# A change to a kernel

A Trainium2 kernel in raw Bass. Each change is traced through the code before it is run; then its result is given, and at the end why.

## The inputs

From the reference program:

~~~python
kernel_name = 'mk_seq_preln_d2_jaxref_r8_7a4823'
~~~

The reference program's inputs, by name, type and shape:

~~~text
L0_attn_x: float32 [32, 256, 128]
L0_attn_wq: float32 [128, 128]
L0_attn_bq: float32 [128]
L0_attn_wk: float32 [128, 128]
L0_attn_bk: float32 [128]
L0_attn_wv: float32 [128, 128]
L0_attn_bv: float32 [128]
L0_attn_wo: float32 [128, 128]
L0_attn_bo: float32 [128]
L0_ffn_ln1_w: float32 [128]
L0_ffn_c_attn_w: float32 [128, 384]
L0_ffn_c_proj_w: float32 [128, 128]
L0_ffn_ln2_w: float32 [128]
L0_ffn_router_w: float32 [128, 8]
L0_ffn_w1: float32 [128, 2048]
L0_ffn_w2: float32 [2048, 128]
L1_attn_ln_g: float32 [128]
L1_attn_ln_b: float32 [128]
L1_attn_W_in: float32 [512, 128]
L1_attn_conv_w: float32 [256, 4]
L1_attn_conv_b: float32 [256]
L1_attn_W_x: float32 [40, 256]
L1_attn_W_dt: float32 [256, 8]
L1_attn_dt_bias: float32 [256]
L1_attn_A_log: float32 [256, 16]
L1_attn_D: float32 [256]
L1_attn_W_out: float32 [128, 256]
L1_ffn_router_weight: float32 [16, 128]
L1_ffn_router_bias: float32 [16]
L1_ffn_gate_up_proj: float32 [16, 128, 256]
L1_ffn_gate_up_bias: float32 [16, 256]
L1_ffn_down_proj: float32 [16, 128, 128]
L1_ffn_down_bias: float32 [16, 128]
~~~

## The kernel

This version passes the check below. Parts that the changes do not touch are left out, as marked.

~~~python
from contextlib import ExitStack
import concourse.bass as bass
from concourse import mybir
ALU = mybir.AluOpType
ACT = mybir.ActivationFunctionType
AX = mybir.AxisListType
F32 = mybir.dt.float32
F32R = mybir.dt.float32r
BF16 = mybir.dt.bfloat16
U32 = mybir.dt.uint32
P = 128
C = 128
H = 16
HD = C // H
S = 256
NSEQ = 2
T = NSEQ * S
# ... lines 18 to 28 left out
DIN = 256
ND = DIN // P
# ... lines 31 to 36 left out
        self.sem, self.per, self.seen = sem, per, 0
    def at(self, it, k):
        assert 0 <= k <= self.per
        return self.sem, it * self.per + k
def steps_of(a, b):
    def front(step, *args):
        if a is not None:
            step(a, *args)
    def back(step, *args):
        if b is not None:
            step(b, *args)
    return front, back
class Steps(Signal):
    def begin(self):
        self.seen = 0
    def note(self, ins):
        self.seen += 1
        assert self.seen <= self.per, "more steps than declared"
        ins.then_inc(self.sem, 1)
    def now(self, it):
        return self.at(it, self.seen)
    def end(self):
        assert self.seen == self.per, self.seen
class Ring:
# ... lines 61 to 69 left out
    def buf(self, use):
        return self.bufs[self.where[use][0]]
    def sem_full(self, use):
        return self.full[self.where[use][0]]
    def sem_free(self, use):
        return self.free[self.where[use][0]]
    def emptied(self, it, use):
        b, k = self.where[use]
        return self.free[b], it * self.per[b] + k
    def filled(self, it, use):
        b = self.where[use][0]
        return self.full[b], it * self.per_full[b] + self.rank[use]
    def released(self, it, use):
        b, k = self.where[use]
        return self.free[b], it * self.per[b] + k + 1
INPUTS = [
    "x", "wqT", "wqsT", "wkT", "wksT", "wvT", "woT", "qk_bias", "bv", "bo", "cos", "sin",
    "ln1", "c_attn", "c_proj", "ln2", "router0", "w1", "w2",
    "ln_g", "ln_b", "WinT", "conv_w", "conv_b", "WxT", "WdtT", "dt_bias", "A_log", "D", "WoutT",
# ... lines 89 to 95 stand in the diff
STACK_DMAS = sum(len(at) for at in STACK_AT.values())
W_READY = 15
SCORES_AT = [[6, 7], [8, 9], [10, 11], [12, 13], [14, 15]] + [[]] * (2 * NCH - 5)
OUT_AT, NEXT_AT = 5, 10
ATTEND_AT = [[2], [3], [4], [5, 6], [7], [8], [9], [10], [11], [12], [13], [14], [15]] + [[]] * (E1 - 13)
OUT1_AT = 13
DVE_CHUNKS = range(1, 2 * NCH, 2)
def normalised(steps):
    turned = {5: (0, 0), H // 2 + 1: (0, 1), H // 2 + 5: (1, 0)}
    return [turned[n] for n in steps if n in turned]
def attention_uses(a):
    up = [("q", a), ("k", a)]
    smax = [[("max", a, s, g) for g in range(6)] for s in range(NSEQ)]
    probs = [[("st", a, s, g) for g in range(H // 2)] for s in range(NSEQ)]
    vt = [[("vT", a, s, half) for half in range(2)] for s in range(NSEQ)]
    return (up + smax[0] + smax[1][:2] + [("mT", a, 0)] + smax[1][2:] + [("mT", a, 1)]
            + probs[0][:6] + [vt[0][0]] + probs[0][6:] + probs[1][:2] + [vt[0][1]] + probs[1][2:6]
            + [vt[1][0]] + probs[1][6:] + [vt[1][1]])
def build_program(nc, inp, out, pairs):
# ... lines 115 to 117 left out
    with ctx:
# ... lines 119 to 122 left out
        def signal(name, per):
            return Signal(sem(name), per)
# ... lines 125 to 134 left out
        conv_w, conv_b = sb("conv_w", [P, ND, NC]), sb("conv_b", [P, ND])
        wx = sb("wx", [P, ND, 2 * NS + NDT])
        wdt = sb("wdt", [2 * NS + NDT, DIN])
        dt_bias, skip = sb("dt_bias", [P, ND]), sb("skip", [P, ND])
        decay = sb("decay", [P, ND, NS])
        wout = sb("wout", [P, ND, C])
# ... lines 141 to 164 left out
        upad = sb("upad", [P, ND * NSEQ, NC - 1 + S])
        u = sb("u", [P, ND, T])
        dt = sb("dt", [P, ND, T])
        y = sb("y", [P, ND, 2, T])
# ... lines 169 to 180 left out
        sp_x, sp_e = dbu[:, 0, :], dbu[:, 1, :]
# ... lines 182 to 201 left out
        ps_bc = ctx.enter_context(nc.psum_tensor("ps_bc", [P, 2 * T], F32))
# ... lines 203 to 212 left out
        bb = ring("bb", [ps_bb[:, :]],
                  ["xfT", "router0"] + [("down0", e) for e in range(E0)] + ["ynT", "dbc"] + [("B", n) for n in range(NS)]
                  + ["out", "yhT", "router1", "gT", "bias"] + [("down1", e) for e in range(E1)])
        bc = ring("bc", [ps_bc[:, :]],
# ... lines 217 to 222 left out
        chunks = [(g, d) for g in range(NCH) for d in range(ND)]
# ... lines 224 to 226 left out
        act_ready = signal("act_ready", E1)
# ... lines 228 to 230 left out
        x_loaded = signal("x_loaded", 16)
        var_a, rstd_s_a, norm_a = signal("var_a", 4), signal("rstd_s_a", 4), signal("norm_a", 4)
        var_b, rstd_s_b, norm_b = signal("var_b", 3), signal("rstd_s_b", 3), signal("norm_b", 3)
        qk_ready = signal("qk_ready", 2)
        p1_ready = signal("p1_ready", 4)
        rest_ready = signal("rest_ready", 2)
        p2_ready, p3_ready = signal("p2_ready", 4), signal("p3_ready", 4)
        parts_out = signal("parts_out", 2 * PART_DMAS * 16)
        stacked = signal("stacked", 2 * STACK_DMAS * 16)
        m1_ready = signal("m1_ready", 4)
        max_out = signal("max_out", 4 * 16)
        max_in = [signal(f"max_in{s}", 2 * 16) for s in range(NSEQ)]
        xbias_ready = signal("xbias_ready", 1)
        acc0_ready = signal("acc0_ready", 1)
        xf_ready, xfl_ready, logits_ready = signal("xf_ready", 1), signal("xfl_ready", 1), signal("logits_ready", 1)
        ex0_ready = signal("ex0_ready", 1)
# ... lines 247 to 253 stand in the diff
        lg1_ready, ex1_ready, g1_ready = signal("lg1_ready", 1), signal("ex1_ready", 1), signal("g1_ready", 1)
        gate_ready, tanh_ready = signal("gate_ready", E1), signal("tanh_ready", E1)
        halved, acc_added = signal("halved", 1), signal("acc_added", E1)
        out_stored = signal("out_stored", 16)
        dve_a = Steps(sem("dve_a"), STEPS_DVE_A)
        dve_b = Steps(sem("dve_b"), STEPS_DVE_B)
        act_steps = Steps(sem("act_steps"), STEPS_ACT)
        raw_w1, raw_gu = da, (dbu, hst)
        W_RAW = [
            (raw_w1[:].rearrange("p a b -> p (a b)"), inp["w1"]),
            (raw_gu[0][:].rearrange("p a (e n) -> p (a e) n", n=2 * F1),
             inp["gate_up"][0:E1 // 2].rearrange("e h n -> h e n")),
            (raw_gu[1][:].rearrange("p a (e n) -> p (a e) n", n=2 * F1),
             inp["gate_up"][E1 // 2:E1].rearrange("e h n -> h e n")),
            (tmp[:, 0:P], inp["mask_qk"]), (tmp[:, P:2 * P], inp["mask_kq"]), (ident[:, :], inp["ident"]), (tmp[0:NPART * 2 * NS, 2 * P:2 * P + 2 * NS], inp["pick"]),
            (decay[:, :, :], inp["A_log"].rearrange("(d p) n -> p d n", p=P)),
        ]
        W_REST = [
# ... lines 272 to 284 left out
            (dt_bias[:, :], inp["dt_bias"]),
# ... lines 286 to 296 left out
        def _(sp):
# ... lines 298 to 303 left out
            def front(it, load_next):
                split = counted(*(part.at(it, 2 * a + w + 1) for a in range(2)
                                  for part in (p1_ready, p2_ready, p3_ready) for w in range(2)))
                copied = counted(*(parts_out.at(it, 16 * PART_DMAS * (a + 1)) for a in range(2)))
                maxima = counted(*(sc.released(it, ("mT", a, s)) for a in range(2) for s in range(NSEQ)))
                max_copied = counted(*(max_out.at(it, 16 * (n + 1)) for n in range(2 * NSEQ)))
                xin_read = counted(norm_a.at(it, 1), xbias_ready.at(it, 1))
                for a in range(2):
                    for i in range(NPART):
                        for w in range(2):
                            sp.wait_ge(*split[(a * NPART + i) * 2 + w])
                            for at in PARTS_AT[w][i]:
                                sp.dma_start(part_dram[w, at].rearrange("d h t -> h d t"), parts[:, w, i, :])\
                                  .then_inc(parts_out.sem, 16)
                    sp.wait_ge(*copied[a])
                    for n in range(len(STACK_AT[0])):
                        rows = slice(2 * n * HD, min(2 * (n + 1) * HD, KS))
                        blocks = (rows.stop - rows.start) // HD
                        for w, dst in enumerate((qs, ks)):
                            at = STACK_AT[w][n]
                            sp.dma_start(dst[rows, :, :].rearrange("r h t -> r (h t)"),
                                         part_dram[w, at:at + blocks].rearrange("b d h t -> (b d) (h t)"))\
                              .then_inc(stacked.sem, 16)
                    if a == 0 and load_next:
                        for mark in xin_read:
                            sp.wait_ge(*mark)
                        sp.dma_start(xin[:, :, :], x_dram[it + 1]).then_inc(x_loaded.sem, 16)
                    for s in range(NSEQ):
                        cols = slice(s * S, (s + 1) * S)
                        sp.wait_ge(*maxima[NSEQ * a + s])
                        sp.dma_start(max_dram[:, :, cols].rearrange("i h t -> h i t"), mparts[:, :, cols])\
                          .then_inc(max_out.sem, 16)
                        sp.wait_ge(*max_copied[NSEQ * a + s])
                        sp.dma_start(qs[KS:KM, :, cols], max_dram[:, :, cols]).then_inc(max_in[s].sem, 16)
            def back(it):
                finished, = counted(acc_added.at(it, E1))
                sp.wait_ge(*finished)
                sp.dma_start(out_dram[it], acc[:, :, :]).then_inc(out_stored.sem, 16)
# ... lines 342 to 353 left out
        def _(pe):
# ... lines 355 to 363 left out
            def qk(it, a):
                pe.wait_ge(*am.released(it, ("xT", a)))
# ... lines 366 to 383 left out
            def max_pass(it, a, s, g):
# ... lines 385 to 397 left out
            def max_turn(it, a, s):
                use = ("mT", a, s)
                pe.wait_ge(*sc.emptied(it, use))
                for g in (4, 5):
                    pe.wait_ge(*sc.released(it, ("max", a, s, g)))
# ... lines 403 to 423 left out
            def values(it, a, s, g):
# ... lines 425 to 429 left out
                if s == 0 and g == 0:
                    pe.wait_ge(*am.released(it, ("v", a)))
                pe.wait_ge(*sc.released(it, use))
# ... lines 433 to 441 left out
                last.then_inc(pr.sem_free(use), 1)
            def values_turn(it, a, s, half):
                use = ("vT", a, s, half)
                pe.wait_ge(*am.released(it, (("pv", s, half), a)))
# ... lines 446 to 451 left out
            def out_turn(it, a):
                pe.wait_ge(*sc.released(it, ("vT", a, NSEQ - 1, 1)))
                pe.wait_ge(*am.emptied(it, ("oT", a)))
                turn(xn, am.buf(("oT", a))).then_inc(am.sem_full(("oT", a)), 1)
            def out_project(it, a):
                pe.wait_ge(*am.released(it, ("oT", a)))
# ... lines 458 to 483 left out
            def up(it, e):
# ... lines 485 to 487 left out
                pe.wait_ge(*bc.emptied(it, use))
                for f in range(2):
                    dst = bc.buf(use)[:, f * T:(f + 1) * T]
# ... lines 491 to 494 left out
                last.then_inc(bc.sem_full(use), 1)
            def down0(it, e):
                use = ("down0", e)
                pe.wait_ge(*bc.released(it, ("up", e)))
# ... lines 499 to 506 left out
            def project_in(it, use, lo):
                if use == "u":
                    pe.wait_ge(*bb.released(it, "ynT"))
                pe.wait_ge(*bc.emptied(it, use))
                for d in range(ND):
                    last = mm(bc.buf(use)[:, d * T:(d + 1) * T], win[:, lo + d * P:lo + (d + 1) * P], ynT[:, :],
                              start=True, stop=True)
                last.then_inc(bc.sem_full(use), 1)
            def project_x(it):
                pe.wait_ge(*u_ready.at(it, 1))
                pe.wait_ge(*bb.emptied(it, "dbc"))
                for d in range(ND):
                    last = mm(bb.buf("dbc")[0:2 * NS + NDT, :], wx[:, d, :], u[:, d, :], start=(d == 0), stop=(d == ND - 1))
                last.then_inc(bb.sem_full("dbc"), 1)
            def project_dt(it):
                pe.wait_ge(*b1_ready.at(it, 1))
                pe.wait_ge(*bc.emptied(it, "dt"))
                for d in range(ND):
                    last = mm(bc.buf("dt")[:, d * T:(d + 1) * T], wdt[2 * NS:2 * NS + NDT, d * P:(d + 1) * P],
                              dtin[2 * NS:2 * NS + NDT, :], start=True, stop=True)
                last.then_inc(bc.sem_full("dt"), 1)
# ... lines 528 to 538 left out
            def spread_c(it, g):
                pe.wait_ge(*bc.emptied(it, ("C", g)))
                if g >= 1:
                    pe.wait_ge(*hsr.filled(it, (g - 1, ND - 1)))
                for j in range(2):
                    last = spread(bc.buf(("C", g))[:, j * T:(j + 1) * T], NS + 2 * g + j)
                last.then_inc(bc.sem_full(("C", g)), 1)
            def project_out(it):
                pe.wait_ge(*y_ready.at(it, 1))
                pe.wait_ge(*bb.emptied(it, "out"))
                for t in range(NT):
                    for d in range(ND):
                        last = mm(bb.buf("out")[:, t * P:(t + 1) * P], y[:, d, 0, t * P:(t + 1) * P], wout[:, d, :],
                                  start=(d == 0), stop=(d == ND - 1))
                last.then_inc(bb.sem_full("out"), 1)
            def gate_up(it, e):
# ... lines 555 to 557 left out
                pe.wait_ge(*bc.emptied(it, use))
                for f in range(2):
                    dst = bc.buf(use)[:, f * T:(f + 1) * T]
# ... lines 561 to 564 left out
                last.then_inc(bc.sem_full(use), 1)
            def gate_bias(it):
# ... lines 567 to 571 left out
                pe.wait_ge(*bb.released(it, "gT"))
                pe.wait_ge(*bb.emptied(it, "bias"))
                for t in range(NT):
                    last = mm(bb.buf("bias")[:, t * P:(t + 1) * P], gT[:, t * P:(t + 1) * P], down_bias[:, :],
                              start=True, stop=True)
                last.then_inc(bb.sem_full("bias"), 1)
# ... lines 578 to 585 left out
            def together(a, b):
# ... lines 587 to 592 left out
                for e in range(E0):
                    if e + 1 < E0:
                        back(up, e + 1)
                    back(down0, e)
                    if e == 0:
                        front(v, 0)
                    if e >= E0 - 2:
                        front(max_pass, 0, 0, e - (E0 - 2))
                for g in (2, 3, 4, 5):
                    front(max_pass, 0, 0, g)
                back(nb_turn, "ynT", norm_b, 1)
                front(max_pass, 0, 1, 0)
                back(project_in, "u", 0)
                back(project_in, "z", DIN)
                front(max_pass, 0, 1, 1)
                front(max_turn, 0, 0)
                back(project_x)
# ... lines 610 to 621 stand in the diff
                    if d == 0 and g >= 1:
                        back(spread_c, g)
                    if d == 0 and g + 1 < NCH:
                        back(spread_b, g + 1)
                    for n in SCORES_AT[c]:
                        front(attend, 0, n // (H // 2), n % (H // 2))
                    if c == OUT_AT - 1:
                        front(values_turn, 0, NSEQ - 1, 1)
                    if c == OUT_AT:
                        front(out_turn, 0)
                    if c == OUT_AT + 1:
                        front(out_project, 0)
                    if c == NEXT_AT:
                        front(x_turn, 1)
                        front(qk, 1)
                        front(v, 1)
                for g in range(4):
                    front(max_pass, 1, 0, g)
                back(project_out)
                front(max_pass, 1, 0, 4)
                back(nb_turn, "yhT", norm_b, 2)
                front(max_pass, 1, 0, 5)
                back(route, "router1", yhf_ready, router1, E1)
                for g in range(2):
                    front(max_pass, 1, 1, g)
                back(gate_up, 0)
                front(max_turn, 1, 0)
                for g in (2, 3):
                    front(max_pass, 1, 1, g)
                back(gate_bias)
                for g in (4, 5):
                    front(max_pass, 1, 1, g)
# ... lines 654 to 677 left out
        def _(dve):
            V = nc.vector
            def statistics(it, k, steps, src, stats, mv, ve, var):
                for t in range(NT):
                    last = V.bn_stats(stats[:, t, :], src[:, t, :])
                steps.note(last)
                dve.wait_ge(*steps.now(it))
# ... lines 685 to 687 left out
                steps.note(last)
                dve.wait_ge(*steps.now(it))
                V.tensor_scalar(ve[:, :], mv[:, :, 1], EPS, None, ALU.add).then_inc(var.sem, 1)
            def apply(it, k, src, dst, mv, rstd, rstd_s, norm):
                dve.wait_ge(*rstd_s.at(it, k + 1))
                for t in range(NT):
                    last = V.tensor_scalar(dst[:, t, :], src[:, t, :], mv[:, t, 0:1], rstd[:, t:t + 1],
                                           ALU.subtract, ALU.mult)
# ... lines 696 to 700 left out
            def stats_b(it, k, src):
                statistics(it, k, dve_b, src, st_b, mv_b, ve_b, var_b)
            def apply_b(it, k, src, dst):
                apply(it, k, src, dst, mv_b, rstd_b, rstd_s_b, norm_b)
            def rope(it):
                for k, (which, dst) in enumerate((("q", qf), ("k", kf))):
                    use = (which, 0)
                    dve.wait_ge(*sc.filled(it, use))
                    if k == 1:
                        dve.wait_ge(*qk_ready.at(it, 1))
                    for lo, col, table, to in ((0, 2 * k, cos, t1), (T, 2 * k + 1, sin, t2)):
                        last = V.scalar_tensor_tensor(
# ... lines 713 to 716 left out
                            op0=ALU.add, op1=ALU.mult)
                    last.then_inc(sc.sem_free(use), 1)
                    dve.wait_ge(*sc.released(it, use))
                    V.tensor_tensor(dst, t1, t2, ALU.add).then_inc(qk_ready.sem, 1)
            def rests(it, a):
                for k, (which, dst) in enumerate((("q", qf), ("k", kf))):
                    dve.wait_ge(*p1_ready.at(it, 2 * a + k + 1))
                    if a == 0:
                        V.tensor_tensor(dst, dst, parts[:, k, 0, :], ALU.subtract).then_inc(rest_ready.sem, 1)
                    else:
                        V.tensor_tensor(dst, sc.buf((which, 1))[:, 0:T], parts[:, k, 0, :], ALU.subtract)\
                            .then_inc(sc.sem_free((which, 1)), 1)
            def take_values(it, a):
                use = ("v", a)
                dve.wait_ge(*am.filled(it, use))
                for t in range(NT):
                    v = am.buf(use)[:, t * P:(t + 1) * P].rearrange("p (h d) -> p h d", d=HD)
                    to = vaug[:, t, 0:H * (HD + 1)].rearrange("p (h d) -> p h d", d=HD + 1)[:, :, 0:HD]
                    if a == 0:
                        last = V.tensor_tensor(to, v,
                                               bv[:, :].rearrange("p (h d) -> p h d", d=HD), ALU.add)
                    else:
                        last = V.tensor_copy(to, v)
                last.then_inc(am.sem_free(use), 1)
            def maximum(it, a, s, g):
                use = ("max", a, s, g)
                dve.wait_ge(*sc.filled(it, use))
                qt, h0, n = (1, 4 * g, S) if g < 4 else (0, 8 * (g - 4), P)
                V.tensor_reduce(mx[:, 2 * s + qt, h0:h0 + 2 * T // n], sc.buf(use).rearrange("p (h k) -> p h k", k=n),
                                AX.X, ALU.max, negate=True).then_inc(sc.sem_free(use), 1)
            def second_part(it, a, s):
                use = ("mT", a, s)
                dve.wait_ge(*sc.filled(it, use))
                dve.wait_ge(*m1_ready.at(it, NSEQ * a + s + 1))
                cols = slice(s * S, (s + 1) * S)
                V.tensor_tensor(mparts[:, 1, cols], sc.buf(use)[0:H, 0:S], mparts[:, 0, cols], ALU.subtract)\
                    .then_inc(sc.sem_free(use), 1)
            def normalise(it, a, s, half):
                use = ("vT", a, s, half)
                dve.wait_ge(*sc.filled(it, use))
                pv = sc.buf(use)[:, 0:4 * P].rearrange("p (t h d) -> p t h d", t=2, d=STRIP)
                dve_a.note(V.reciprocal(recip[:, :, :], pv[:, :, :, HD]))
                dve.wait_ge(*dve_a.now(it))
                cols = slice(half * C // 2, (half + 1) * C // 2)
                V.tensor_tensor(xn[:, 2 * s:2 * s + 2, cols].rearrange("p t (h d) -> p t h d", d=HD), pv[:, :, :, 0:HD],
                                recip[:, :, :].unsqueeze(3).to_broadcast([P, 2, H // 2, HD]), ALU.mult)\
                    .then_inc(sc.sem_free(use), 1)
            def residual(it, dst, use, other):
                dve.wait_ge(*am.filled(it, use))
                V.tensor_tensor(dst[:, :, :], am.buf(use).rearrange("p (t c) -> p t c", c=C), other[:, :, :], ALU.add)\
                    .then_inc(am.sem_free(use), 1)
                dve.wait_ge(*am.released(it, use))
            def route(it, steps, ro, exp_ready, sums_all, done=None):
                e, k = ro["e"], ro["k"]
                dve.wait_ge(*exp_ready.at(it, 1))
                if sums_all:
                    V.tensor_reduce(ro["r"][:, :], ro["ex"][:, :, :], AX.X, ALU.add)
# ... lines 774 to 777 left out
                steps.note(last)
                dve.wait_ge(*steps.now(it))
                if sums_all:
                    V.reciprocal(ro["m"][:, :], ro["r"][:, :])
                else:
                    V.tensor_reduce(ro["r"][:, :], ro["top"][:, :, 0:k], AX.X, ALU.add)
                for t in range(NT):
                    last = V.max_index(ro["idx"][:, t, :], ro["top"][:, t, :], ro["ex"][:, t, :])
                steps.note(last)
                dve.wait_ge(*steps.now(it))
                if not sums_all:
                    V.reciprocal(ro["m"][:, :], ro["r"][:, :])
                steps.note(V.tensor_copy(ro["idxf"][:, :, :], ro["idx"][:, :, :]))
                dve.wait_ge(*steps.now(it))
# ... lines 792 to 797 left out
                steps.note(last)
                dve.wait_ge(*steps.now(it))
# ... lines 800 to 803 left out
                steps.note(last)
                dve.wait_ge(*steps.now(it))
                last = V.tensor_reduce(ro["g"][:, :, :].rearrange("p t e -> p (t e)"),
                                       ro["hot"][:, :, :].rearrange("p t (e k) -> p (t e) k", k=k), AX.X, ALU.add)
                if done is None:
                    steps.note(last)
                    dve.wait_ge(*steps.now(it))
# ... lines 811 to 813 left out
            def weigh(it, line, use, gates, e, total):
                dve.wait_ge(*line.filled(it, use))
                for t in range(NT):
                    last = V.scalar_tensor_tensor(out=total[:, t, :], in0=line.buf(use)[:, t * P:(t + 1) * P],
                                                  scalar=gates[:, t, e:e + 1], in1=total[:, t, :],
                                                  op0=ALU.mult, op1=ALU.add)
                last.then_inc(line.sem_free(use), 1)
            def split_x(it, use, ready):
                dve.wait_ge(*bb.released(it, use))
                V.tensor_tensor(yhl[:, :], ynT[:, :], yhh[:, :], ALU.subtract).then_inc(ready.sem, 1)
            def logits0(it):
                dve.wait_ge(*bb.filled(it, "router0"))
                logits = bb.buf("router0")[:, 0:NT * E0].rearrange("p (t e) -> p t e", e=E0)
                dve_b.note(V.tensor_reduce(ro0["m"][:, :], logits, AX.X, ALU.max))
                dve.wait_ge(*dve_b.now(it))
                V.tensor_tensor(ro0["ex"][:, :, :], logits, ro0["m"][:, :].unsqueeze(2).to_broadcast([P, NT, E0]),
                                ALU.subtract).then_inc(bb.sem_free("router0"), 1)
            def route0(it):
                route(it, dve_b, ro0, ex0_ready, False)
                dve.wait_ge(*acc0_ready.at(it, 1))
            def add0(it, e):
                if e >= 1:
                    dve.wait_ge(*bb.released(it, ("down0", e - 1)))
                weigh(it, bb, ("down0", e), ro0["g"], e, x2)
            def convolve(it):
                dve.wait_ge(*bc.released(it, "u"))
                for k in range(NC):
                    for d in range(ND):
# ... lines 842 to 844 left out
                        if k == 0:
                            last = V.tensor_scalar(dst, src, w, conv_b[:, d:d + 1], ALU.mult, ALU.add)
                        else:
                            last = V.scalar_tensor_tensor(out=dst, in0=src, scalar=w, in1=dst,
                                                          op0=ALU.mult, op1=ALU.add)
                    if k < NC - 1:
                        dve_b.note(last)
                        dve.wait_ge(*dve_b.now(it))
                last.then_inc(conv_ready.sem, 1)
            def split_bc(it):
                dve.wait_ge(*b1_ready.at(it, 1))
                V.tensor_tensor(bcr[:, :], bb.buf("dbc")[0:2 * NS, :], bcp[0:2 * NS, :], ALU.subtract)\
                    .then_inc(bb.sem_free("dbc"), 1)
                dve.wait_ge(*b2_ready.at(it, 1))
                V.tensor_tensor(bcp[4 * NS:6 * NS, :], bcr[:, :], bc2[:, :], ALU.subtract).then_inc(b3_ready.sem, 1)
            def start_y(it):
                dve.wait_ge(*u_ready.at(it, 1))
# ... lines 862 to 867 stand in the diff
            def softplus(it):
                dve.wait_ge(*spw_ready.at(it, 1))
# ... lines 870 to 877 stand in the diff
                    .then_inc(dt_ready.sem, 1)
            def scan(it, c):
                use = chunks[c]
                dve.wait_ge(*dar.filled(it, use))
                dve.wait_ge(*dbr.filled(it, use))
                dve.wait_ge(*hsr.emptied(it, use))
                V.tensor_tensor_scan(hsr.buf(use), dar.buf(use), dbr.buf(use), 0.0, ALU.mult, ALU.add)\
                    .then_inc(dar.sem_free(use), 1)
            def times_c(it, c):
                use = chunks[c]
                g, d = use
                dve.wait_ge(*dar.released(it, use))
                if d == 0:
                    dve.wait_ge(*bc.filled(it, ("C", g)))
                V.tensor_tensor(hsr.buf(use), hsr.buf(use), bc.buf(("C", g)), ALU.mult)\
                    .then_inc(hsr.sem_full(use), 1)
# ... lines 894 to 897 left out
            def dt_b_u(it, c):
                use = chunks[c]
                dve.wait_ge(*dtu_ready.at(it, 1))
                dve.wait_ge(*bb.released(it, ("B", 2 * use[0] + 1)))
                if c >= 2:
                    dve.wait_ge(*dar.released(it, chunks[c - 2]))
# ... lines 904 to 906 left out
            def finish_y(it):
                dve.wait_ge(*hsr.released(it, chunks[-1]))
                dve.wait_ge(*hsr.released(it, chunks[-2]))
                V.tensor_tensor(y[:, :, 0, :], y[:, :, 0, :], y[:, :, 1, :], ALU.add).then_inc(y_sum.sem, 1)
                dve.wait_ge(*y_sum.at(it, 1))
                dve.wait_ge(*bc.released(it, "z"))
                ys = y[:, :, 0, :].rearrange("p d (s t) -> p d s t", s=NSEQ)
                V.tensor_tensor(ys, ys, zs.rearrange("p (d s) t -> p d s t", s=NSEQ), ALU.mult).then_inc(y_ready.sem, 1)
            def add_out(it):
                dve.wait_ge(*bb.filled(it, "out"))
                dve.wait_ge(*base_ready.at(it, 1))
                V.tensor_tensor(xl[:, :, :], bb.buf("out").rearrange("p (t c) -> p t c", c=C), xl[:, :, :], ALU.add)\
                    .then_inc(bb.sem_free("out"), 1)
                dve.wait_ge(*bb.released(it, "out"))
            def logits1(it):
                dve.wait_ge(*bb.filled(it, "router1"))
                V.tensor_tensor(ro1["ex"][:, :, :], bb.buf("router1")[:, 0:NT * E1].rearrange("p (t e) -> p t e", e=E1),
                                router_bias[:, :].unsqueeze(1).to_broadcast([P, NT, E1]), ALU.add)\
                    .then_inc(bb.sem_free("router1"), 1)
                dve.wait_ge(*bb.released(it, "router1"))
                dve_b.note(V.tensor_reduce(ro1["m"][:, :], ro1["ex"][:, :, :], AX.X, ALU.max))
                dve.wait_ge(*dve_b.now(it))
                V.tensor_tensor(ro1["ex"][:, :, :], ro1["ex"][:, :, :],
                                ro1["m"][:, :].unsqueeze(2).to_broadcast([P, NT, E1]), ALU.subtract)\
                    .then_inc(lg1_ready.sem, 1)
            def route1(it):
                route(it, dve_b, ro1, ex1_ready, True, g1_ready)
                V.tensor_scalar(half_gates[:, :, :], ro1["g"][:, :, :], 0.5, None, ALU.mult).then_inc(halved.sem, 1)
            def start_acc(it):
                dve.wait_ge(*bb.filled(it, "bias"))
                dve.wait_ge(*out_stored.at(it, 0))
                V.tensor_tensor(acc[:, :, :], bb.buf("bias").rearrange("p (t c) -> p t c", c=C), xl[:, :, :], ALU.add)\
                    .then_inc(bb.sem_free("bias"), 1)
                dve.wait_ge(*bb.released(it, "bias"))
            def load_gate_up(it, e):
                use, b = ("gu", e), e % 2
                dve.wait_ge(*bc.filled(it, use))
                V.tensor_scalar(gate_b[b], bc.buf(use)[:, 0:T], gu_bias[:, e:e + 1], LIMIT, ALU.add, ALU.min)\
                    .then_inc(gate_ready.sem, 1)
                V.tensor_scalar(up_b[b], bc.buf(use)[:, T:2 * T], gu_bias[:, E1 + e:E1 + e + 1], LIMIT + 1,
                                ALU.add, ALU.min).then_inc(bc.sem_free(use), 1)
            def activate(it, e):
                b = e % 2
                dve.wait_ge(*bc.released(it, ("gu", e)))
                dve_b.note(V.scalar_tensor_tensor(out=up_b[b], in0=up_b[b], scalar=1.0 - LIMIT, in1=gate_b[b],
                                                  op0=ALU.max, op1=ALU.mult))
                dve.wait_ge(*dve_b.now(it))
                dve.wait_ge(*tanh_ready.at(it, e + 1))
                if e >= 2:
                    dve.wait_ge(*bb.filled(it, ("down1", e - 2)))
                V.scalar_tensor_tensor(out=act_bufs[b], in0=tanh_b[b], scalar=1.0, in1=up_b[b],
                                       op0=ALU.add, op1=ALU.mult).then_inc(act_ready.sem, 1)
# ... lines 959 to 973 left out
            V.tensor_scalar(gu_bias[:, E1:2 * E1], gu_bias[:, E1:2 * E1], 1.0, None, ALU.add).then_inc(w_ready, 1)
            dve.wait_ge(w_ready, 3)
            for hi, lo, raw in splits:
                V.tensor_tensor(lo, raw, hi, ALU.subtract).then_inc(w_ready, 1)
            dve.wait_ge(w_ready, W_READY - 1)
            V.memset(da[:, :, :].rearrange("p b (j s) -> p (b j) s", s=S)[:, :, 0], 0.0).then_inc(w_ready, 1)
            def together(a, b):
                front, back = steps_of(a, b)
                dve_a.begin()
                dve_b.begin()
# ... lines 984 to 992 left out
                for e in range(E0):
# ... lines 994 to 996 left out
                    if e >= E0 - 2:
                        front(maximum, 0, 0, e - (E0 - 2))
                if b is not None:
                    dve.wait_ge(*bb.released(b, ("down0", E0 - 1)))
                back(stats_b, 0, x2)
                front(maximum, 0, 0, 2)
                back(apply_b, 0, x2, xl)
                if b is not None:
                    dve.wait_ge(*norm_b.at(b, 1))
                back(stats_b, 1, xl)
                front(maximum, 0, 0, 3)
                back(apply_b, 1, xl, nb)
                front(maximum, 0, 0, 4)
                front(maximum, 0, 0, 5)
                front(maximum, 0, 1, 0)
                back(convolve)
                front(maximum, 0, 1, 1)
                front(second_part, 0, 0)
# ... lines 1015 to 1027 stand in the diff
                    back(scan, c)
                    back(times_c, c)
                    for s, half in normalised(SCORES_AT[c - 1] if c else [5]):
                        front(normalise, 0, s, half)
                    if c == OUT_AT:
                        front(normalise, 0, NSEQ - 1, 1)
                    if c == OUT_AT + 1:
                        if a is not None:
                            dve.wait_ge(*xbias_ready.at(a, 1))
                        front(residual, x1, ("proj", 0), x1)
                        front(stats_a, 1, x1)
                    if c == OUT_AT + 2:
                        front(apply_a, 1, x1, xa)
                        if a is not None:
                            dve.wait_ge(*norm_a.at(a, 2))
                        front(stats_a, 2, xa)
                    if c == OUT_AT + 3:
# ... lines 1045 to 1048 left out
                for g in range(2):
                    front(maximum, 1, 0, g)
                back(finish_y)
                for g in (2, 3):
                    front(maximum, 1, 0, g)
                back(add_out)
                back(stats_b, 2, xl)
                front(maximum, 1, 0, 4)
                back(apply_b, 2, xl, nb)
                front(maximum, 1, 0, 5)
                back(split_x, "yhT", yhl_ready)
                back(logits1)
                for g in range(2):
                    front(maximum, 1, 1, g)
                back(load_gate_up, 0)
                front(second_part, 1, 0)
                back(route1)
                for g in (2, 3):
                    front(maximum, 1, 1, g)
                back(start_acc)
                for g in (4, 5):
                    front(maximum, 1, 1, g)
                front(second_part, 1, 1)
# ... lines 1072 to 1086 left out
                if b is not None:
                    dve_b.end()
# ... lines 1089 to 1094 left out
        def _(act):
            A = nc.scalar.activation
            def x_copy(it, a):
                use = ("xT", a)
                act.wait_ge(*am.filled(it, use))
                A(xnT[:, :], am.buf(use), ACT.Identity, scale=1.0 if a == 0 else ln1[:, 0:1])\
                    .then_inc(am.sem_free(use), 1)
            def first_parts(it, a):
                act.wait_ge(*parts_out.at(it, 16 * PART_DMAS * a))
                for k, (which, src) in enumerate((("q", qf), ("k", kf))):
                    if a == 0:
                        act.wait_ge(*qk_ready.at(it, k + 1))
                    else:
                        act.wait_ge(*sc.filled(it, (which, 1)))
                        src = sc.buf((which, 1))[:, 0:T]
                    A(parts[:, k, 0, :], src, ACT.Copy).then_inc(p1_ready.sem, 1)
            def second_parts(it, a):
                for k, (which, src) in enumerate((("q", qf), ("k", kf))):
                    if a == 0:
                        act.wait_ge(*rest_ready.at(it, k + 1))
                    else:
                        act.wait_ge(*sc.released(it, (which, 1)))
                    A(parts[:, k, 1, :], src, ACT.Copy).then_inc(p2_ready.sem, 1)
            def first_part(it, a, s):
                use = ("mT", a, s)
                act.wait_ge(*sc.filled(it, use))
                A(mparts[:, 0, s * S:(s + 1) * S], sc.buf(use)[0:H, 0:S], ACT.Copy).then_inc(m1_ready.sem, 1)
            def exponent(it, a, s, g):
                use = ("st", a, s, g)
                act.wait_ge(*sc.filled(it, use))
                act.wait_ge(*pr.emptied(it, use))
                A(pr.buf(use), sc.buf(use)[:, 0:768], ACT.Exp, scale=SCALE).then_inc(sc.sem_free(use), 1)
# ... lines 1127 to 1130 left out
            def values_copy(it, a, s, half):
                use = (("pv", s, half), a)
                act.wait_ge(*pr.released(it, ("st", a, s, 4 * half + 3)))
                if half or s:
                    act.wait_ge(*sc.filled(it, ("vT", a, s, 0) if half else ("vT", a, s - 1, 1)))
                A(xnT[:, :], am.buf(use), ACT.Copy).then_inc(am.sem_free(use), 1)
            def out_copy(it, a):
                use = ("oT", a)
                act.wait_ge(*am.filled(it, use))
                A(xnT[:, :], am.buf(use), ACT.Copy).then_inc(am.sem_free(use), 1)
            def xf_copy(it):
                act.wait_ge(*bb.filled(it, "xfT"))
                A(ynT[:, :], bb.buf("xfT"), ACT.Identity, scale=ln2[:, 0:1]).then_inc(xf_ready.sem, 1)
                A(yhh[:, :], bb.buf("xfT"), ACT.Identity, scale=ln2[:, 0:1]).then_inc(bb.sem_free("xfT"), 1)
            def exp0(it):
                act.wait_ge(*bb.released(it, "router0"))
                A(ro0["ex"][:, :, :], ro0["ex"][:, :, :], ACT.Exp).then_inc(ex0_ready.sem, 1)
            def gelu(it, e):
                act.wait_ge(*bc.filled(it, ("up", e)))
                if e >= 2:
                    act.wait_ge(*bb.filled(it, ("down0", e - 2)))
                A(hid_bufs[e % 2], bc.buf(("up", e)), ACT.Gelu).then_inc(bc.sem_free(("up", e)), 1)
            def yn_copy(it):
                act.wait_ge(*bb.filled(it, "ynT"))
                A(ynT[:, :], bb.buf("ynT"), ACT.Identity, scale=ln_g[:, 0:1], bias=ln_b[:, 0:1])\
                    .then_inc(bb.sem_free("ynT"), 1)
            def u_copy(it):
                act.wait_ge(*bc.filled(it, "u"))
                act.wait_ge(*y_ready.at(it, 0))
                A(upad[:, :, NC - 1:NC - 1 + S], bc.buf("u").rearrange("p (d t) -> p d t", t=S), ACT.Copy)\
                    .then_inc(bc.sem_free("u"), 1)
            def silu_u(it):
                act.wait_ge(*conv_ready.at(it, 1))
                A(u[:, :, :], u[:, :, :], ACT.Silu).then_inc(u_ready.sem, 1)
            def silu_z(it):
                act.wait_ge(*bc.filled(it, "z"))
                A(zs, bc.buf("z").rearrange("p (d t) -> p d t", t=S), ACT.Silu).then_inc(bc.sem_free("z"), 1)
            def split_bc(it):
                act.wait_ge(*bb.filled(it, "dbc"))
                act_steps.note(A(dtin[2 * NS:2 * NS + NDT, :], bb.buf("dbc")[2 * NS:2 * NS + NDT, :], ACT.Copy))
                A(bcp[0:2 * NS, :], bb.buf("dbc")[0:2 * NS, :], ACT.Copy).then_inc(b1_ready.sem, 1)
                act.wait_ge(*bb.released(it, "dbc"))
                A(bc2[:, :], bcr[:, :], ACT.Copy).then_inc(b2_ready.sem, 1)
                A(bcp[2 * NS:4 * NS, :], bcr[:, :], ACT.Copy).then_inc(b2c_ready.sem, 1)
# ... lines 1175 to 1186 stand in the diff
                A(sp_l, sp_w, ACT.Ln).then_inc(spl_ready.sem, 1)
            def b_rows(it, g):
                for d in range(ND if g >= 1 else 0):
                    act.wait_ge(*dbr.filled(it, (g - 1, d)))
                for j in range(2):
                    use = ("B", 2 * g + j)
                    act.wait_ge(*bb.filled(it, use))
                    A(brow[:, j, :], bb.buf(use), ACT.Copy).then_inc(bb.sem_free(use), 1)
            def decays(it, g, d):
                use = (g, d)
                if use == chunks[0]:
                    act.wait_ge(*dt_ready.at(it, 1))
                act.wait_ge(*dar.emptied(it, use))
                for j in range(2):
                    last = A(dar.buf(use)[:, j * T:(j + 1) * T].rearrange("p (s t) -> p s t", s=NSEQ)[:, :, 1:S],
                             dt[:, d, :].rearrange("p (s t) -> p s t", s=NSEQ)[:, :, 1:S],
                             ACT.Exp, scale=decay[:, d, 2 * g + j:2 * g + j + 1])
                last.then_inc(dar.sem_full(use), 1)
            def yh_copy(it):
                act.wait_ge(*bb.filled(it, "yhT"))
                A(ynT[:, :], bb.buf("yhT"), ACT.Copy).then_inc(yhf_ready.sem, 1)
                A(yhh[:, :], bb.buf("yhT"), ACT.Copy).then_inc(bb.sem_free("yhT"), 1)
            def exp1(it):
                act.wait_ge(*lg1_ready.at(it, 1))
                A(ro1["ex"][:, :, :], ro1["ex"][:, :, :], ACT.Exp).then_inc(ex1_ready.sem, 1)
            def g_copy(it):
                act.wait_ge(*bb.filled(it, "gT"))
                A(gT[:, :], bb.buf("gT")[0:E1, :], ACT.Copy).then_inc(bb.sem_free("gT"), 1)
            def tanh(it, e):
# ... lines 1216 to 1218 left out
                A(tanh_b[e % 2], gate_b[e % 2], ACT.Tanh, scale=ALPHA / 2).then_inc(tanh_ready.sem, 1)
            def weigh1(it, e):
                use = ("down1", e)
                act.wait_ge(*bb.filled(it, use))
# ... lines 1223 to 1226 left out
                for t in range(NT):
                    last = A(weighed[e % 2][:, t * P:(t + 1) * P], bb.buf(use)[:, t * P:(t + 1) * P], ACT.Copy,
                             scale=half_gates[:, t, e:e + 1])
                last.then_inc(bb.sem_free(use), 1)
            def together(a, b):
                front, back = steps_of(a, b)
                act_steps.begin()
                back(xf_copy)
                front(x_copy, 0)
                back(exp0)
                back(gelu, 0)
                front(first_parts, 0)
                back(gelu, 1)
                front(second_parts, 0)
                for e in range(2, E0):
                    back(gelu, e)
                back(yn_copy)
                back(u_copy)
                back(silu_u)
# ... lines 1246 to 1256 stand in the diff
                back(decays, 0, 1)
                front(exponent, 0, 0, 3)
                front(exponent, 0, 0, 4)
                front(exponent, 0, 0, 5)
                for c, (g, d) in enumerate(chunks):
                    if 1 <= c < len(chunks) - 1:
                        back(decays, *chunks[c + 1])
                    if d == 0 and g + 1 < NCH:
                        back(b_rows, g + 1)
                    for n in SCORES_AT[c]:
                        front(exponent, 0, n // (H // 2), n % (H // 2))
                    if c == OUT_AT:
                        front(out_copy, 0)
                    if c == NEXT_AT:
                        front(x_copy, 1)
                        front(first_parts, 1)
# ... lines 1273 to 1290 left out
                if b is not None:
                    act_steps.end()
            act.wait_ge(w_load, LOADS)
            A(decay[:, :, :], decay[:, :, :], ACT.Exp).then_inc(w_decay, 1)
            act.wait_ge(w_decay, 1)
            A(decay[:, :, :], decay[:, :, :], ACT.Copy, scale=-1.0).then_inc(w_decay, 1)
# ... lines 1297 to 1304 left out
        def _(pool):
# ... lines 1306 to 1309 left out
            def third_parts(it, a):
                for k, src in enumerate((qf, kf)):
                    pool.wait_ge(*p2_ready.at(it, 2 * a + k + 1))
                    G(parts[:, k, 2, :], src, parts[:, k, 1, :], ALU.subtract).then_inc(p3_ready.sem, 1)
            def power_a(it, k):
                power(it, k, ve_a, rstd_a, var_a, rstd_s_a)
            def add1(it, e):
                pool.wait_ge(*bb.released(it, ("down1", e)))
                if e >= 1:
                    pool.wait_ge(*acc_added.at(it, e))
                G(acc[:, :, :], acc[:, :, :], weighed[e % 2].rearrange("p (t c) -> p t c", c=C), ALU.add)\
# ... lines 1321 to 1323 left out
            def x_bias(it):
                pool.wait_ge(*x_loaded.at(it, 16))
                pool.wait_ge(*acc0_ready.at(it, 0))
                G(x1[:, :, :], xin[:, :, :], bo[:, :].unsqueeze(1).to_broadcast([P, NT, C]), ALU.add)\
                    .then_inc(xbias_ready.sem, 1)
            def residuals(it):
                pool.wait_ge(*am.released(it, ("proj", 1)))
                pool.wait_ge(*base_ready.at(it, 0))
                G(x2[:, :, :], x1[:, :, :], xa[:, :, :], ALU.add).then_inc(acc0_ready.sem, 1)
            def base(it):
                pool.wait_ge(*norm_b.at(it, 2))
                G(xl[:, :, :], x2[:, :, :], xl[:, :, :], ALU.add).then_inc(base_ready.sem, 1)
            def dt_b_u(it, c):
                use = chunks[c]
                g, d = use
                if d == 0:
                    pool.wait_ge(*bb.released(it, ("B", 2 * g + 1)))
                if c >= 2:
                    pool.wait_ge(*dar.released(it, chunks[c - 2]))
                G(dbr.buf(use).rearrange("p (j t) -> p j t", j=2), brow[:, :, :],
                  u[:, d, :].unsqueeze(1).to_broadcast([P, 2, T]), ALU.mult).then_inc(dbr.sem_full(use), 1)
            def add_y(it, c):
                use = chunks[c]
                g, d = use
                pool.wait_ge(*hsr.filled(it, use))
                if g >= 1:
                    pool.wait_ge(*hsr.released(it, chunks[c - 2]))
                h2 = hsr.buf(use).rearrange("p (j t) -> p j t", j=2)
                if g == 0:
                    G(y[:, d, 0, :], y[:, d, 0, :], h2[:, 0, :], ALU.add)
                    ins = nc.gpsimd.tensor_copy(y[:, d, 1, :], h2[:, 1, :])
                else:
                    ins = G(y[:, d, :, :], y[:, d, :, :], h2, ALU.add)
                ins.then_inc(hsr.sem_free(use), 1)
# ... lines 1358 to 1414 left out
def kernel(**inputs):
# ... lines 1416 to 1423 left out
    arrays = {
# ... lines 1425 to 1434 left out
        "WinT": i[m + "W_in"].T, "conv_w": i[m + "conv_w"], "conv_b": i[m + "conv_b"].reshape(ND, P).T,
        "WxT": np.concatenate([wx[NDT:], wx[:NDT]]).T, "WdtT": i[m + "W_dt"].T,
        "dt_bias": i[m + "dt_bias"].reshape(ND, P).T, "A_log": i[m + "A_log"], "D": i[m + "D"].reshape(ND, P).T, "WoutT": i[m + "W_out"].T,
# ... lines 1438 to 1454 left out
~~~

## The check

Each version is built for the chip and then run in the instruction-level simulator with its race detector on. The run must end, and the outputs must be finite and agree with the reference within bounds. A version can fail by a data race, a semaphore race, a deadlock, NaN or inf, wrong values, a read of memory that it has not written, or a refusal by the build. The simulator fills memory that was never written with NaN and refuses most reads of bytes that still belong to an earlier tile.

## Change 1, to the kernel above

~~~diff
--- before.py
+++ after.py
@@ -89,7 +89,7 @@
     "router1T", "router_bias", "gate_up", "gate_up_biasT", "down", "down_bias",
     "ident", "pick", "mask_qk", "mask_kq", "expert0", "expert1", "ones",
 ]
-STEPS_DVE_A, STEPS_DVE_B, STEPS_ACT = 16, 40, 2
+STEPS_DVE_A, STEPS_DVE_B, STEPS_ACT = 16, 40, 1
 PARTS_AT = {0: ((0, 1), (2, 3), (4, 5)), 1: ((0, 3), (1,), (2,))}
 PART_DMAS = sum(len(at) for parts_at in PARTS_AT.values() for at in parts_at)
 STACK_AT = {0: (0, 1, 2, 4, 4), 1: (0, 2, 1, 0, 2)}
@@ -247,7 +247,8 @@
         base_ready = signal("base_ready", 1)
         conv_ready, u_ready = signal("conv_ready", 1), signal("u_ready", 1)
         b1_ready, b2_ready, b2c_ready, b3_ready = (signal(n, 1) for n in ("b1_ready", "b2_ready", "b2c_ready", "b3_ready"))
-        spe_ready, spw_ready, spl_ready = signal("spe_ready", 1), signal("spw_ready", 1), signal("spl_ready", 1)
+        spa_ready, spe_ready, spw_ready, spl_ready = (signal(n, ND if n == "spa_ready" else 1) for n in
+                                                  ("spa_ready", "spe_ready", "spw_ready", "spl_ready"))
         dt_ready, dtu_ready = signal("dt_ready", 1), signal("dtu_ready", 1)
         y_sum, y_skip, y_ready = signal("y_sum", 1), signal("y_skip", 1), signal("y_ready", 1)
         yhf_ready, yhl_ready = signal("yhf_ready", 1), signal("yhl_ready", 1)
@@ -610,12 +611,12 @@
                 for g in (2, 3):
                     front(max_pass, 0, 1, g)
                 back(project_dt)
-                for g in (4, 5):
-                    front(max_pass, 0, 1, g)
+                front(max_pass, 0, 1, 4)
                 back(spread_b, 0)
+                front(max_pass, 0, 1, 5)
+                back(spread_c, 0)
                 front(max_turn, 0, 1)
                 front(attend, 0, 0, 0)
-                back(spread_c, 0)
                 for g in range(1, 6):
                     front(attend, 0, 0, g)
                 for c, (g, d) in enumerate(chunks):
@@ -862,6 +863,13 @@
                 for d in range(ND):
                     last = V.tensor_scalar(y[:, d, 0, :], u[:, d, :], skip[:, d:d + 1], None, ALU.mult)
                 last.then_inc(y_skip.sem, 1)
+            def softplus_x(it):
+                dve.wait_ge(*bc.filled(it, "dt"))
+                for d in range(ND):
+                    dve.wait_ge(*spa_ready.at(it, d + 1))
+                    last = V.tensor_scalar(sp_x[:, d * T:(d + 1) * T], bc.buf("dt")[:, d * T:(d + 1) * T],
+                                           dt_bias[:, d:d + 1], 0.0, ALU.add, ALU.max)
+                last.then_inc(bc.sem_free("dt"), 1)
             def softplus_w(it):
                 dve.wait_ge(*spe_ready.at(it, 1))
                 V.tensor_scalar(sp_w, sp_e, 1.0, None, ALU.add).then_inc(spw_ready.sem, 1)
@@ -870,8 +878,8 @@
                 dve_b.note(V.scalar_tensor_tensor(out=sp_e, in0=sp_w, scalar=-1.0, in1=sp_e,
                                                   op0=ALU.add, op1=ALU.subtract))
                 dve.wait_ge(*dve_b.now(it))
-                dve_b.note(V.scalar_tensor_tensor(out=sp_x, in0=sp_x, scalar=0.0, in1=sp_e,
-                                                  op0=ALU.max, op1=ALU.subtract))
+                dve.wait_ge(*bc.released(it, "dt"))
+                dve_b.note(V.tensor_tensor(sp_x, sp_x, sp_e, ALU.subtract))
                 dve.wait_ge(*dve_b.now(it))
                 dve.wait_ge(*spl_ready.at(it, 1))
                 V.tensor_tensor(dt[:, :, :].rearrange("p d t -> p (d t)"), sp_x, sp_l, ALU.add)\
@@ -1015,13 +1023,14 @@
                 front(maximum, 0, 1, 2)
                 front(maximum, 0, 1, 3)
                 back(split_bc)
+                back(softplus_x)
+                front(maximum, 0, 1, 4)
                 back(start_y)
-                front(maximum, 0, 1, 4)
-                front(maximum, 0, 1, 5)
                 back(softplus_w)
-                front(second_part, 0, 1)
                 back(softplus)
                 back(dt_u)
+                front(maximum, 0, 1, 5)
+                front(second_part, 0, 1)
                 for c in range(len(chunks)):
                     if c + 1 in DVE_CHUNKS:
                         back(dt_b_u, c + 1)
@@ -1175,12 +1184,9 @@
             def softplus_exp(it):
                 act.wait_ge(*bc.filled(it, "dt"))
                 for d in range(ND):
-                    last = A(sp_x[:, d * T:(d + 1) * T], bc.buf("dt")[:, d * T:(d + 1) * T], ACT.Identity,
-                             bias=dt_bias[:, d:d + 1])
-                last.then_inc(bc.sem_free("dt"), 1)
-                act.wait_ge(*bc.released(it, "dt"))
-                act_steps.note(A(sp_e, sp_x, ACT.Abs))
-                act.wait_ge(*act_steps.now(it))
+                    A(sp_e[:, d * T:(d + 1) * T], bc.buf("dt")[:, d * T:(d + 1) * T], ACT.Abs,
+                      bias=dt_bias[:, d:d + 1]).then_inc(spa_ready.sem, 1)
+                act.wait_ge(*spa_ready.at(it, ND))
                 A(sp_e, sp_e, ACT.Exp, scale=-1.0).then_inc(spe_ready.sem, 1)
             def softplus_ln(it):
                 act.wait_ge(*spw_ready.at(it, 1))
@@ -1246,11 +1252,11 @@
                 back(silu_z)
                 front(first_part, 0, 0)
                 back(split_bc)
+                back(softplus_exp)
+                back(softplus_ln)
                 back(b_rows, 0)
-                back(softplus_exp)
                 front(first_part, 0, 1)
                 front(exponent, 0, 0, 0)
-                back(softplus_ln)
                 front(exponent, 0, 0, 1)
                 back(decays, 0, 0)
                 front(exponent, 0, 0, 2)
~~~

### Trace

1. The hunks in order.
 - `STEPS_ACT` goes from 2 to 1.
 - New signal `spa_ready`, per = ND = 2; the other three keep per 1.
 - PE order becomes max_pass(0,1,4), spread_b(0), max_pass(0,1,5), spread_c(0), max_turn(0,1), attend. Rings sc, bb and bc are involved.
 - New DVE `softplus_x` reads bc "dt" in PSUM, writes `sp_x`, and frees "dt".
 - DVE `softplus` gains a wait on `bc.released(it, "dt")`, and the max/subtract becomes a plain subtract.
 - DVE order becomes split_bc, softplus_x, maximum 4, start_y, softplus_w, softplus, dt_u, maximum 5, second_part(0,1).
 - ACT `softplus_exp` writes `sp_e` by Abs with bias straight from PSUM, then runs Exp.
 - ACT order becomes split_bc, softplus_exp, softplus_ln, b_rows(0), first_part(0,1), exponents.

2. Step counts. `act_steps.note` remains once, in ACT `split_bc`; the note on the old Abs is gone. `end()` needs seen == per, so 1 == 1. On DVE, `softplus` noted twice and still does, and `softplus_x` notes nothing, so 40 holds.

3. The signal. `spa_ready.at(it, k)` gives it*2 + k. Trip 0: ACT increments to 1, then 2; DVE waits 1, 2; ACT waits 2. Trip 1: values 3 and 4, waits 3 and 4. All increments come from ACT, one per Abs, so no second engine can meet a wait. ND is a module constant and four names take four signals. The change adds one semaphore. The full count of the kernel cannot be formed from the printed lines, but one more is small against the 256 on the core, of which some are reserved.

4. Arithmetic. Old: `sp_x` = x+b, `sp_e` = exp(-|x+b|), w = 1+e, e' = (w-1)-e, result max(x+b,0) - e' + ln w. New: `softplus_x` gives (x + dt_bias) max 0. ACT computes `func(scale*in + bias)`, so Abs gives |x+b|. The subtract and the final add are the same. The values agree.

5. Operand legality. `V.tensor_scalar` takes one PSUM tensor input, a [P,1] pointer scalar and an immediate, with output in SBUF. `load_gate_up` has that same form from `bc.buf(use)`, which shows that the operand mix builds. ACT reads PSUM and writes SBUF fp32, with a [P,1] bias. The slices are T = 512 fp32, one bank each.

6. Do ACT and DVE meet in one PSUM bank? "dt" spans 2*T fp32, two banks. ACT d=0 reads bank 0 and increments to 1. DVE waits 1 and reads bank 0, while ACT d=1 may be reading bank 1. DVE reads bank 1 only after `spa_ready.at(it, 2)`. The Trainium skill's PSUM page makes a collision a matter of the same bank and quadrant, reads against reads included. Here the two banks are separate at every moment, closed by `dve.wait_ge(*spa_ready.at(it, d + 1))`.

7. Can PE overwrite "dt" while ACT still reads it? The free increment has moved from ACT to DVE. `spread_c` waits `bc.emptied(it, ("C", 0))`, which needs the "dt" release. That release sits on the second DVE read, which was issued after wait spa = 2, and spa = 2 follows completion of both ACT reads. The DVE read of d=0 comes earlier on a strict FIFO queue. Both readers are covered. The free semaphore now takes its "dt" increment from DVE, after ACT's for "z". PE fills "dt" only after `bc.emptied(it, "dt")`, and DVE increments only after that fill, so the increments stay in sequence.

8. RAW on `sp_e`. ACT Abs writes both halves, `act.wait_ge(*spa_ready.at(it, ND))` precedes the in-place Exp, and `spe_ready` precedes DVE's `sp_w`. Closed.

9. RAW on `sp_x`. DVE writes it in `softplus_x`; `softplus` waits `bc.released(it, "dt")`, the increment on the last of those writes, before the subtract. The in-place result is noted and waited on before the add. Closed.

10. Does writing `sp_x` from DVE rather than ACT meet an old user of `dbu[:, 0, :]`? The previous trip's scans read dbr on DVE itself, after `dbr.filled`. Other aliases sit in left-out lines. Pool work of the previous trip is ordered with DVE through `acc0_ready` in route0 if residuals follow it on Pool; that Pool order is not printed. Later, Pool's dt_b_u(0) writes the dbr buffer. In the old order b_rows(0) already preceded the softplus, so the release of ("B", 1) never protected `sp_x`; the protecting wait must be in left-out Pool lines, and dt_u still follows softplus. Now the release comes later, which adds order.

11. Does spread_b(0) deadlock? bb has one buffer, so ("B",1) needs ("B",0) released by ACT b_rows(0). ACT reaches b_rows(0) after softplus_ln, which waits `spw_ready`. DVE reaches softplus_w after split_bc, softplus_x, maximum(0,1,4) and start_y. Maximum 4 needs max_pass 4, which PE issues before spread_b(0). Max_pass 4 needs older max uses, which DVE frees with maximum 2 and 3 before split_bc. softplus_x needs "dt" filled, and project_dt is earlier on PE, and needs ACT's two Abs, which come before ACT's softplus_ln. No edge returns to spread_b(0).

12. The next part of the cycle. PE then runs max_pass 5, which needs at most maximum 4 freed, even for one sc buffer. spread_c(0) needs softplus_x, already past. max_turn(0,1) waits for max 4 and max 5 released. DVE reaches maximum 5 after softplus (needs `spl_ready`, ACT before b_rows) and dt_u, whose waits are left out but whose body is unchanged. ACT first_part(0,1) waits the mT fill, and DVE second_part waits `m1_ready`; each producer is ahead. ACT exponent 0 waits attend 0, which PE issues after max_turn, as before. decays(0,0) waits `dt_ready`, which DVE gives before maximum 5. It runs through.

13. Order-sensitive data. sc use order max 2..5 then mT is kept on PE and DVE. bc order dt, then C0, is kept; bb order dbc, B0, B1 is kept. spread_c(0) still follows spread_b(0), so the `bcp` waits made there still precede it. `start_y` reads `u` before dt_u. With a or b None, whole front or back calls vanish, with the waits guarded by `is not None`, and no remaining wait crosses to a vanished side. Last chunks are untouched.

14. Weighing. The riskiest new access is DVE's read of "dt" beside ACT's read of the same tensor, with the release now on DVE alone. It is closed by the `spa_ready` wait per bank. The cross-engine cycle through spread_b(0) closes because max_pass 4 precedes it and maximum 5 was moved past the softplus. Residual doubt lies in left-out aliases and Pool waits. The forecast is a pass.

Verdict before the run: it passes the check (chance of passing: 89 in 100).

### Result

The version passed the check. It also gave the right result on a Trainium2 chip.

## Why change 1 passed

A near version failed with a data race:

~~~text
PsumBankConflict: PSUM bank conflict (core 0): DVE READ(ps_bc) and the earlier Activation READ(ps_bc) both use PSUM bank 5, partitions 0-31, and nothing orders them: the earlier instruction is Activation instruction #84 and engine DVE is only synchronized with Activation instructions through #82.
Prior Instruction I-7601 : ACT Activation wait:S[bc_full0]>=11 out=[dt.float32@sb_dbu_set+1024:[[2048, 128], [1, 512]]] in=[dt.float32@ps_bc_set:[[1024, 128], [1, 512]], dt.float32@sb_dt_bias_set:[[2, 128], [1, 1]], 1, 0] func=ActivationFunctionType.Abs 
[cut]
~~~

From that version to this one:

~~~diff
--- before.py
+++ after.py
@@ -248,5 +248,6 @@
         conv_ready, u_ready = signal("conv_ready", 1), signal("u_ready", 1)
         b1_ready, b2_ready, b2c_ready, b3_ready = (signal(n, 1) for n in ("b1_ready", "b2_ready", "b2c_ready", "b3_ready"))
-        spa_ready, spe_ready, spw_ready, spl_ready = (signal(n, 1) for n in ("spa_ready", "spe_ready", "spw_ready", "spl_ready"))
+        spa_ready, spe_ready, spw_ready, spl_ready = (signal(n, ND if n == "spa_ready" else 1) for n in
+                                                  ("spa_ready", "spe_ready", "spw_ready", "spl_ready"))
         dt_ready, dtu_ready = signal("dt_ready", 1), signal("dtu_ready", 1)
         y_sum, y_skip, y_ready = signal("y_sum", 1), signal("y_skip", 1), signal("y_ready", 1)
@@ -866,6 +867,5 @@
                 dve.wait_ge(*bc.filled(it, "dt"))
                 for d in range(ND):
-                    if d == ND - 1:
-                        dve.wait_ge(*spa_ready.at(it, 1))
+                    dve.wait_ge(*spa_ready.at(it, d + 1))
                     last = V.tensor_scalar(sp_x[:, d * T:(d + 1) * T], bc.buf("dt")[:, d * T:(d + 1) * T],
                                            dt_bias[:, d:d + 1], 0.0, ALU.add, ALU.max)
@@ -1185,8 +1185,7 @@
                 act.wait_ge(*bc.filled(it, "dt"))
                 for d in range(ND):
-                    last = A(sp_e[:, d * T:(d + 1) * T], bc.buf("dt")[:, d * T:(d + 1) * T], ACT.Abs,
-                             bias=dt_bias[:, d:d + 1])
-                last.then_inc(spa_ready.sem, 1)
-                act.wait_ge(*spa_ready.at(it, 1))
+                    A(sp_e[:, d * T:(d + 1) * T], bc.buf("dt")[:, d * T:(d + 1) * T], ACT.Abs,
+                      bias=dt_bias[:, d:d + 1]).then_inc(spa_ready.sem, 1)
+                act.wait_ge(*spa_ready.at(it, ND))
                 A(sp_e, sp_e, ACT.Exp, scale=-1.0).then_inc(spe_ready.sem, 1)
             def softplus_ln(it):
~~~

The easiest place to break was bank sharing on "dt": ACT's Abs and DVE's `softplus_x` both read `bc.buf("dt")` once PE has filled it. Both are reads, but the deciding rule, from the PSUM skill page, is that two engines on one bank and quadrant at once collide, reads against reads included. The message applies the same rule.

Each half is 512 fp32, one bank. ACT now increments `spa_ready` after each Abs, and `dve.wait_ge(*spa_ready.at(it, d + 1))` holds each DVE half until ACT has finished that half. While DVE reads half 0, ACT can only be in half 1 or already past its reads of "dt".

The near version shows what this prevents. There DVE waited for `spa_ready` only `if d == ND - 1`, so its half 0 read followed only `bc.filled(it, "dt")`. The message names the ACT Abs with input offset 0 and bias offset 0, the d = 0 instruction, in bank 5. ACT's is instruction #84, while DVE was synchronized only through #82. The DVE instruction is not named; its half 0 `tensor_scalar` is the likely one. Whether the near version collides on a chip is not run.

The wait also carries the buffer release: the second DVE read follows both Abs reads, so its `bc.sem_free("dt")` covers ACT too before `spread_c` writes.

The trace in hindsight. The forecast was right. Step 6 decided it: it asked whether ACT and DVE meet in one bank and closed that with the per-half `spa_ready` wait, the very line the near version lacked for half 0. Step 7 correctly carried the release through the same wait. Step 10 rested on left-out Pool order and aliases of `dbu`, and step 12 on the unprinted waits of `dt_u`; step 3 could not total the semaphores. The simulator's pass settles these for the build and the checker, and the chip run gave the right result.

To carry over. When a second engine starts reading a PSUM tensor that another engine still reads, check for each bank that a semaphore orders the two reads, the first bank included, and that the release covers both readers.
